# A change to a kernel

A Trainium2 kernel in raw Bass. Each change is traced through the code before it is run; then its result is given, and at the end why.

## The inputs

The reference program's inputs, by name, type and shape:

~~~text
x: float32 [32, 56, 128]
ctx_768: float32 [32, 1500, 96]
g_xattn: float32 [1]
g_ffn: float32 [1]
L0_xattn_Wq: float32 [128, 128]
L0_xattn_bq: float32 [128]
L0_xattn_Wk: float32 [96, 128]
L0_xattn_bk: float32 [128]
L0_xattn_Wv: float32 [96, 128]
L0_xattn_bv: float32 [128]
L0_xattn_Wo: float32 [128, 128]
L0_xattn_bo: float32 [128]
L0_ffn_Wg: float32 [128, 8]
L0_ffn_bg: float32 [8]
L0_ffn_W1: float32 [8, 128, 512]
L0_ffn_b1: float32 [8, 512]
L0_ffn_W2: float32 [8, 512, 128]
L0_ffn_b2: float32 [8, 128]
~~~

## The kernel

This version passes the check below. Parts that the changes do not touch are left out, as marked.

~~~python
from contextlib import ExitStack
import concourse.bass as bass
from concourse import mybir
F32 = mybir.dt.float32
F32R = mybir.dt.float32r
ALU = mybir.AluOpType
ACT = mybir.ActivationFunctionType
AX_X = mybir.AxisListType.X
P = 128
def gated_xattn_moe(nc, x, ctx, g_xattn, g_ffn, Wq, bq, Wk, bk, Wv, bv, Wo, bo,
                    Wg, bg, W1, b1, W2, b2, out):
    B, NQ, D = x.shape
    _, NK, KD = ctx.shape
    HEADS = 16
    HD = D // HEADS
    SCALE = float(HD) ** -0.5
    LN_EPS, GATE_EPS = 1e-5, 1e-12
    KT = 12
    KP = NK // KT
    HQ = HEADS * NQ
    HALF = HQ // 2
    SIDE = P // 2
    CR = KD + 1
    GT = 4
    NG = KT // GT
    CK = GT * KP
    MT = HQ // P
    MN = MT * NG
    PAIRS = HEADS // 2
    PQ = 2 * NQ
    VW = 32
    J, R = 4, 2
    TOK = B * NQ
    TT = TOK // P
    NE, HID = W1.shape[0], W1.shape[2]
    SL = HID // P
    NU = NE * SL
    CH = TOK // HALF
# ... lines 39 to 45 stand in the diff
            return stack.enter_context(nc.sbuf_tensor(name, shape, dt))
        def psum(name, shape):
            return stack.enter_context(nc.psum_tensor(name, shape, F32))
        def sem(name):
            return stack.enter_context(nc.semaphore(name))
        x1_dram = nc.dram_tensor("x1_scratch", [TOK, D], F32, kind="Internal").ap()
        scores_ps = psum("scores_ps", [P, 2, 2, 512])
        prep_ps = psum("prep_ps", [P, 2, 512])
        pv_ps = psum("pv_ps", [P, 512])
        misc_ps = psum("misc_ps", [P, 512])
        ident = sb("ident", [P, P])
# ... lines 57 to 63 left out
        wv_rows = sb("wv_rows", [CR, D])
        wo = sb("wo", [P, D])
        gate_in = sb("gate_in", [P, 2])
        gate_tanh = sb("gate_tanh", [P, 2])
        bo_b = sb("bo_b", [NQ, D])
        bo_gated = sb("bo_gated", [NQ, D])
        wg = sb("wg", [P, NE])
# ... lines 71 to 83 stand in the diff
        ctxT = sb("ctxT", [CR, KT, KP])
        key_h = sb("key_h", [P, KT, KP], F32R)
        key_l = sb("key_l", [P, KT, KP], F32R)
        maxT = sb("maxT", [MT, P], F32R)
        keys = sb("keys", [P, 2, 2, 2, KT, KP], F32R)
# ... lines 89 to 95 left out
        val_all = sb("val_all", [P, 2, KT, PAIRS, VW])
# ... lines 97 to 100 left out
        x1 = [sb(f"x1_{k}", [NQ, D]) for k in range(2)]
# ... lines 102 to 107 left out
        xn2 = sb("xn2", [NQ, D])
# ... lines 109 to 112 left out
        heads = sb("heads", [NQ, D])
        headsT = sb("headsT", [P, NQ])
# ... lines 115 to 123 stand in the diff
        lmax = sb("lmax", [P, TT])
        lexp = sb("lexp", [P, TT, NE])
# ... lines 126 to 139 stand in the diff
        x1_loaded = sem("x1_loaded")
        out_stored = sem("out_stored")
# ... lines 142 to 144 left out
        tanh_ready = sem("tanh_ready")
# ... lines 146 to 152 stand in the diff
        ln_rstd = [sem(f"ln{n}_rstd") for n in (1, 2)]
        ln_done = [sem(f"ln{n}_done") for n in (1, 2)]
        xn_transposed = sem("xn_transposed")
        xnT_copied = sem("xnT_copied")
# ... lines 157 to 172 left out
        maxT_ready = sem("maxT_ready")
# ... lines 174 to 176 left out
        scored = sem("scored")
        exp_done = sem("exp_done")
        pv_done = sem("pv_done")
        acc_copied = sem("acc_copied")
        acc_transposed = sem("acc_transposed")
        den_ready = sem("den_ready")
        heads_ready = sem("heads_ready")
# ... lines 184 to 187 left out
        x1_ready = sem("x1_ready")
# ... lines 189 to 196 stand in the diff
        gates_transposed = sem("gates_transposed")
# ... lines 198 to 207 stand in the diff
        x1_b = x1_dram.rearrange("(b q) d -> b q d", q=NQ)
# ... lines 209 to 227 left out
        def _(sp):
            sp.dma_start(x_res[0][:], x[0]).then_inc(x_res_loaded[0], 16)
            sp.dma_start(nat[0][:, :, 0:KD], ctx_v[0]).then_inc(nat_loaded[0], 16)
            sp.wait_ge(early_loaded, EARLY_LOADS * 16)
            sp.wait_ge(nat_loaded[0], 16)
            sp.dma_start(x_res[1][:], x[1]).then_inc(x_res_loaded[1], 16)
            sp.dma_start(nat[1][:, :, 0:KD], ctx_v[1]).then_inc(nat_loaded[1], 16)
            for dst, src in ((gate_in[:, 0:1], row(g_xattn).to_broadcast([P, 1])),
# ... lines 236 to 243 stand in the diff
                sp.dma_start(nat[k][:, :, 0:KD], ctx_v[b]).then_inc(nat_loaded[k], 16)
            def copy_keys(b, k):
                sp.wait_ge(k_l_ready, NG * b + NG)
                if not (isinstance(b, int) and b < 2):
                    sp.wait_ge(scored, KT * b - KT)
                halves = (slice(0, SIDE), slice(SIDE, P))
# ... lines 250 to 272 left out
            def main(b, k, ahead, more):
                c, m = b + 1, 1 - k
                if more:
                    load_ctx(b + 3, m)
                if ahead >= 1:
                    copy_keys(c, m)
                if not is_first(b):
                    store(b - 1, m)
                if more:
# ... lines 282 to 300 stand in the diff
            for n in range(4):
                sp.wait_ge(y_ready, n + 1)
                tiles = slice(4 * n, min(4 * n + 4, TT))
                sp.dma_start(out_tok[:, tiles], tok[:, tiles]).then_inc(out_stored, 16)
            sp.wait_ge(out_stored, 64)
        @block.gpsimd
        def _(pool):
            nc.gpsimd.memset(ident[:], 0.0).then_inc(blanks_ready, 1)
# ... lines 309 to 370 left out
            for n, rows in ((0, slice(SIDE, P)), (1, slice(0, SIDE))):
# ... lines 372 to 375 left out
                nc.gpsimd.memset(val[k][:, :, :, HD * 2:VW], 1.0).then_inc(ones_ready, 1)
# ... lines 377 to 387 stand in the diff
                    residual_bias(b + 1, 1 - k, is_first(b))
# ... lines 389 to 402 stand in the diff
                             (wk_rows[0:KD, :], Wk), (wk_rows[KD:CR, :], row(bk)),
                             (wv_rows[0:KD, :], Wv), (wv_rows[KD:CR, :], row(bv))):
                act.dma_start(dst, src).then_inc(early_loaded, 16)
            def copy_ctx(b, g):
                act.wait_ge(ctx_transposed, NG * b + g + 1)
                nc.scalar.activation(ctxT[:, GT * g:GT * g + GT, :],
                                     prep_ps[0:CR, g % 2, 0:CK].rearrange("c (t p) -> c t p", p=KP),
                                     ACT.Copy).then_inc(ctx_copied, 1)
            def key_high(b, g):
# ... lines 412 to 414 left out
                src = prep_ps[:, 1 - g % 2, 0:CK].rearrange("c (t p) -> c t p", p=KP)
                tiles = slice(GT * g, GT * g + GT)
# ... lines 417 to 436 left out
            def finish_acc(b):
                act.wait_ge(pv_done, KT * b + KT)
                nc.scalar.activation(acc[:].rearrange("p r a q -> p (r a q)"), pv_ps[:, 0:R * PQ],
                                     ACT.Copy).then_inc(acc_copied, 1)
            def finish_heads(b):
                act.wait_ge(heads_transposed, b + 1)
                nc.scalar.activation(headsT[:], misc_ps[:, 0:NQ], ACT.Copy).then_inc(headsT_copied, 1)
            def tokens_high(b):
                act.wait_ge(x2_transposed, b + 1)
                nc.scalar.activation(x2_h[:, bass.ds(b * NQ, NQ)], misc_ps[:, 0:NQ], ACT.Copy
                                     ).then_inc(x2_h_ready, 1)
# ... lines 448 to 457 left out
            act.wait_ge(late_loaded, LATE_LOADS * 16)
# ... lines 459 to 466 stand in the diff
            copy_max(0)
            copy_q(1)
            key_high(1, 2)
            def main(b, k, ahead):
                c, d, m, first = b + 1, b + 2, 1 - k, is_first(b)
                for t in range(KT):
                    act.wait_ge(scored, KT * b + t + 1)
                    if not (first and t < 2):
                        act.wait_ge(pv_done, KT * b + t - 1)
                    nc.scalar.activation(prob[t % 2][:].rearrange("p (n q) -> p n q", n=2),
                                         scores_ps[0:KP, t % 2, :, 0:HALF], ACT.Exp,
                                         scale=SCALE).then_inc(exp_done, 1)
# ... lines 479 to 494 left out
                    if ahead >= 2:
# ... lines 496 to 498 left out
                            copy_xnT(d)
# ... lines 500 to 521 stand in the diff
            def norm_stats(n, src, b):
                nc.vector.bn_stats(stats[n][:], src).then_inc(ln_stats[n], 1)
                dve.wait_ge(ln_stats[n], b + 1)
            def norm_var(n):
                nc.vector.bn_aggr(mean_var[n][:], stats[n][:]).then_inc(ln_var[n], 1)
            def norm_apply(n, dst, src, b):
                dve.wait_ge(ln_rstd[n], b + 1)
                nc.vector.tensor_scalar(dst, src, mean_var[n][:, 0:1], rstd[n][:], ALU.subtract, ALU.mult
                                        ).then_inc(ln_done[n], 1)
            def key_low(b, g):
                dve.wait_ge(k_h_ready, NG * b + g + 1)
                tiles = slice(GT * g, GT * g + GT)
# ... lines 534 to 549 left out
            def normalise(b):
                v = misc_ps[0:NQ, :].rearrange("q (r a j w) -> q r a j w", r=R, a=2, j=J)
                dve.wait_ge(acc_transposed, b + 1)
                nc.vector.reciprocal(den_inv[:].rearrange("q (n a) -> q n a", a=1),
                                     misc_ps[0:NQ, :].rearrange("q (n w) -> q n w", w=VW)[:, :, 2 * HD:2 * HD + 1]
                                     ).then_inc(den_ready, 1)
                dve.wait_ge(den_ready, b + 1)
                for a in range(2):
                    for r in range(R):
                        o = heads[:].rearrange("q (r j a d) -> q r a j d", r=R, j=J, a=2)[:, r, a]
                        d = den_inv[:].rearrange("q (r a j w) -> q r a j w", r=R, a=2, w=1)[:, r, a]
                        ins = nc.vector.tensor_tensor(o, v[:, r, a, :, HD * a:HD * a + HD],
                                                      d.to_broadcast([NQ, J, HD]), ALU.mult)
                ins.then_inc(heads_ready, 1)
            def residual(b, k):
                dve.wait_ge(projected, b + 1)
                dve.wait_ge(x_bo_ready, b + 1)
                nc.vector.scalar_tensor_tensor(out=x1[k][:], in0=misc_ps[0:NQ, 0:D], scalar=gate_tanh[0:NQ, 0:1],
                                               in1=x_bo[k][:], op0=ALU.mult, op1=ALU.add).then_inc(x1_ready, 1)
                dve.wait_ge(x1_ready, b + 1)
                norm_stats(1, x1[k][:], b)
            def tokens_low(b):
                dve.wait_ge(x2_h_ready, b + 1)
                cols = bass.ds(b * NQ, NQ)
                nc.vector.tensor_tensor(x2_l[:, cols], misc_ps[:, 0:NQ], x2_h[:, cols].bitcast(F32), ALU.subtract
                                        ).then_inc(x2_l_ready, 1)
# ... lines 576 to 599 left out
            nc.vector.tensor_scalar(bo_gated[:], bo_b[:], gate_tanh[0:NQ, 0:1], None, ALU.mult).then_inc(bo_ready, 1)
# ... lines 601 to 604 left out
            dve.wait_ge(late_loaded, LATE_LOADS * 16)
# ... lines 606 to 615 stand in the diff
                    if not first:
                        if t == 5:
                            residual(b - 1, m)
                            if ahead == 0:
# ... lines 620 to 625 stand in the diff
                        if ahead >= 1 and 1 <= t <= 7:
                            if t == 7 and n == 1 and ahead >= 2:
                                load_stats(d, k)
                            reduce_chunk(c, NG * (t - 1) + n)
                            if t == 5 and n == 0 and not first:
                                norm_var(1)
                            if t == 7 and n == 1 and ahead >= 2:
                                norm_var(0)
                    if ahead >= 1 and t == 7:
                        negate_max(c)
                    if not first and t == 8:
                        tokens_low(b - 1)
                    if ahead >= 2:
                        if t == 8:
                            norm_apply(0, xn[:], x_res[k][:], d)
                        if t == 10:
                            key_low(d, 0)
                            key_low(d, 1)
# ... lines 644 to 706 stand in the diff
                w = min(4, TT - 4 * n)
                tiles = tok[:, 4 * n:4 * n + w, :].rearrange("p t d -> p (t d)")
                nc.vector.scalar_tensor_tensor(out=tiles, in0=scores_ps[:, n // 2, n % 2, 0:w * P],
                                               scalar=gate_tanh[:, 1:2], in1=tiles,
                                               op0=ALU.mult, op1=ALU.add).then_inc(y_ready, 1)
        @block.tensor
        def _(pe):
            mm = nc.tensor.matmul
# ... lines 715 to 789 left out
            def value_tile(b, k, t, first):
# ... lines 791 to 795 left out
                for r in range(R):
                    for j in range(J):
                        p = J * r + j
                        last = mm(pv_ps[VW * j:VW * j + VW, r * PQ:(r + 1) * PQ], val[k][:, t, p, :],
# ... lines 800 to 802 left out
            def transpose_acc(b):
                for r in range(R):
                    for a in range(2):
                        n = 2 * r + a
                        last = nc.tensor.transpose(misc_ps[0:NQ, n * P:(n + 1) * P], acc[:, r, a, :], ident[:])
                last.then_inc(acc_transposed, 1)
            def transpose_heads(b):
                nc.tensor.transpose(misc_ps[:, 0:NQ], heads[:], ident[0:NQ, 0:NQ]).then_inc(heads_transposed, 1)
# ... lines 811 to 816 stand in the diff
            pe.wait_ge(ones_ready, 2)
            ctx_transpose(0, 0, 0)
            ctx_transpose(0, 0, 1)
            pe.wait_ge(ln_done[0], 1)
# ... lines 821 to 827 left out
            for n in range(MN):
# ... lines 829 to 834 left out
                mm(scores_ps[:, (n % 4) // 2, n % 2, 0:CK],
                   q_h[0][:].rearrange("p h q -> p (h q)")[:, n // NG * P:(n // NG + 1) * P],
                   key_h[:, GT * g:GT * g + GT, :], start=True, stop=True).then_inc(max_scored, 1)
# ... lines 838 to 842 left out
                        ctx_transpose(1, 1, g)
# ... lines 844 to 850 stand in the diff
            project_keys(1, 1)
            transpose_xn(1)
            pe.wait_ge(xnT_copied, 3)
            pe.wait_ge(neg_max_ready, 1)
            max_row(0)
            pe.wait_ge(maxT_ready, 1)
# ... lines 857 to 859 left out
            def main(b, k, ahead):
                c, d, m, first = b + 1, b + 2, 1 - k, is_first(b)
                for t in range(KT):
# ... lines 863 to 871 left out
                    if ahead >= 2 and t == 10:
                        project_keys(d, 0)
                    if not first:
                        if t == 2:
                            pe.wait_ge(acc_copied, b)
                            if ahead >= 1:
# ... lines 878 to 883 stand in the diff
                            pe.wait_ge(ln_done[1], b)
                            if ahead >= 1:
                                pe.wait_ge(val_copied, NG * c + NG)
                    if ahead == 1 and t == 8:
                        ready_for_max(b, first)
                    if ahead >= 2 and t == 10:
                        pe.wait_ge(ln_done[0], d + 1)
                        pe.wait_ge(maxT_ready, c + 1)
# ... lines 892 to 906 left out
                    if ahead >= 2:
# ... lines 908 to 916 left out
                        if t == 11:
                            project_q(d)
# ... lines 919 to 990 stand in the diff
                                               sumT[:, t * P:(t + 1) * P], ident[:])
                last.then_inc(y_transposed, 1)
# ... lines 993 to 1012 left out
~~~

## The check

Each version is built for the chip and then run in the instruction-level simulator with its race detector on. The run must end, and the outputs must be finite and agree with the reference within bounds. A version can fail by a data race, a semaphore race, a deadlock, NaN or inf, wrong values, a read of memory that it has not written, or a refusal by the build. The simulator fills memory that was never written with NaN and refuses most reads of bytes that still belong to an earlier tile. The race detector takes semaphore waits and drains, with what follows from them, as order. Queue order serves between TensorE's matmuls and transposes, except in the row-tile case below; on another engine it does not order a compute instruction's write after an earlier compute instruction's read, whatever the distance. It also counts as data races, when nothing orders them, two engines on one PSUM bank and 32-partition quadrant, reads included; two matmuls from different row tiles of one tiling mode into one bank and quadrant; and two Pool instructions in which different Q7 cores both read or both write the same 16 partitions, the cores being counted from each operand's start partition. A wait on an engine's compute instruction covers its earlier compute instructions. Most reads of SBUF or PSUM bytes last written under another tensor's name are refused, padding included.

## Change 1, to the kernel above

~~~diff
--- before.py
+++ after.py
@@ -39,7 +39,11 @@
     TOP = 2
     VALUE_STEPS = (0, 5, 6)
     GATE_STEPS = 19
-    EARLY_LOADS, LATE_LOADS = 6, 9
+    GATED = TT // 2
+    SLOTS = 4
+    LAG = 3
+    STAGES = 3
+    EARLY_LOADS, LATE_LOADS = 6, 8
     assert KT * KP == NK and MT * P == HQ and TT * P == TOK and CH * HALF == TOK and D == P
     with ExitStack() as stack:
         def sb(name, shape, dt=F32):
@@ -71,13 +75,10 @@
         wg_h = sb("wg_h", [P, NE], F32R)
         wg_l = sb("wg_l", [P, NE], F32R)
         bg_b = sb("bg_b", [P, NE])
-        w1 = sb("w1", [P, NE, HID])
-        b1_rows = sb("b1_rows", [NU, P])
-        b1_c = sb("b1_c", [P, NU])
-        w2 = sb("w2", [P, NU, D])
-        b2_r = sb("b2_r", [2 * NE, D])
-        b2_h = sb("b2_h", [2 * NE, D], F32R)
-        b2_l = sb("b2_l", [2 * NE, D], F32R)
+        w1_h = sb("w1_h", [P, NE, HID], F32R)
+        w1_l = sb("w1_l", [P, NE, HID], F32R)
+        b_rows = sb("b_rows", [NU + NE, P])
+        b_cols = sb("b_cols", [P, NU + NE])
         lower = sb("lower", [P, NE, NE])
         expert_pick = sb("expert_pick", [2 * NE, NE, P], F32R)
         nat = [sb(f"nat{k}", [KP, KT, CR]) for k in range(2)]
@@ -115,9 +116,18 @@
         x2_h = sb("x2_h", [P, TOK], F32R)
         x2_l = sb("x2_l", [P, TOK], F32R)
         keys_flat = keys[:].rearrange("p a b c t n -> p (a b c t n)")
-        w1_h = keys_flat[:, 0:NE * HID].rearrange("p (e h) -> p e h", e=NE)
-        w1_l = keys_flat[:, NE * HID:2 * NE * HID].rearrange("p (e h) -> p e h", e=NE)
+        w2_hl = keys_flat[:, 0:2 * NU * D].rearrange("p (e a s d) -> p e a s d", e=NE, a=2, s=SL)
+        w2_early = 2 * KT * KP * 2 // (2 * HID)
+        gelu_hl = keys_flat[:, 2 * NU * D:2 * NU * D + 2 * SLOTS * HALF]
+        gelu_h, gelu_l = (gelu_hl[:, n * SLOTS * HALF:(n + 1) * SLOTS * HALF].rearrange("p (s q) -> p s q", s=SLOTS)
+                          for n in range(2))
+        val0_flat = val_all[:, 0].rearrange("p t a d -> p (t a d)")
+        gelu = val0_flat[:, 0:SLOTS * HALF].rearrange("p (s q) -> p s q", s=SLOTS)
+        scaled_out = val0_flat[:, SLOTS * HALF:(SLOTS + 2) * HALF].rearrange("p (s q) -> p s q", s=2)
+        gate_rows = val_all[:, 1].rearrange("p t a d -> p (t a d)")[:, 0:2 * HALF].rearrange("p (s q) -> p s q", s=2)
+        gate_hl = sb("gate_hl", [P, TT, 2 * NE], F32R)
         tok = sb("tok", [P, TT, D])
+        stage = tok[:].rearrange("p t d -> p (t d)")[:, 0:STAGES * HID].rearrange("p (n h) -> p n h", n=STAGES)
         sumT = sb("sumT", [P, TOK])
         gT2 = sb("gT2", [2 * NE, TOK], F32R)
         logit = sb("logit", [P, TT, NE])
@@ -126,14 +136,11 @@
         lsum = sb("lsum", [P, TT])
         gates = sb("gates", [P, TT, NE])
         rank = sb("rank", [P, TT, NE])
-        cmp_gt = sumT[:, 0:HALF * 2].rearrange("p (t n) -> p t n", t=TT)
-        cmp_eq = sumT[:, HALF * 2:].rearrange("p (t n) -> p t n", t=TT)
-        gate_hl = key_h[:].rearrange("p t n -> p (t n)")[:, 0:TT * 2 * NE].rearrange("p (t e) -> p t e", t=TT)
-        gelu, gated = (val_all[:, k].rearrange("p t a d -> p (t a d)")[:, 0:3 * HALF]
-                       .rearrange("p (n q) -> p n q", n=3) for k in range(2))
+        cmp_gt = sumT[:, HALF * 2:HALF * 3].rearrange("p (t n) -> p t n", t=GATED)
+        cmp_eq = sumT[:, HALF * 3:].rearrange("p (t n) -> p t n", t=GATED)
         early_loaded = sem("early_loaded")
         late_loaded = sem("late_loaded")
-        w_loaded = sem("w_loaded")
+        stage_loaded = [sem(f"stage_loaded{n}") for n in range(STAGES)]
         nat_loaded = [sem(f"nat_loaded{k}") for k in range(2)]
         x_res_loaded = [sem(f"x_res_loaded{k}") for k in range(2)]
         x1_stored = [sem(f"x1_stored{k}") for k in range(2)]
@@ -146,7 +153,7 @@
         weights_split = sem("weights_split")
         wq_ready = sem("wq_ready")
         bo_ready = sem("bo_ready")
-        b1_transposed = sem("b1_transposed")
+        b_transposed = sem("b_transposed")
         ln_stats = [sem(f"ln{n}_stats") for n in (1, 2)]
         ln_var = [sem(f"ln{n}_var") for n in (1, 2)]
         ln_eps = [sem(f"ln{n}_eps") for n in (1, 2)]
@@ -189,8 +196,8 @@
         x2_transposed = sem("x2_transposed")
         x2_h_ready = sem("x2_h_ready")
         x2_l_ready = sem("x2_l_ready")
-        w1_h_ready = sem("w1_h_ready")
-        w1_split = sem("w1_split")
+        w_h_ready = sem("w_h_ready")
+        w_split = sem("w_split")
         logits_done = sem("logits_done")
         gate_step = sem("gate_step")
         gate_exp = sem("gate_exp")
@@ -198,10 +205,13 @@
         gates_copied = sem("gates_copied")
         hidden_done = sem("hidden_done")
         gelu_done = sem("gelu_done")
+        gelu_h_ready = sem("gelu_h_ready")
+        gelu_l_ready = sem("gelu_l_ready")
         spread_done = sem("spread_done")
-        gated_done = sem("gated_done")
+        spread_copied = sem("spread_copied")
+        multiplied = sem("multiplied")
+        scaled = sem("scaled")
         summed = sem("summed")
-        sum_copied = sem("sum_copied")
         y_transposed = sem("y_transposed")
         y_ready = sem("y_ready")
         ctx_v = ctx.rearrange("b (p t) c -> b p t c", t=KT)
@@ -236,8 +246,7 @@
                              (gate_in[:, 1:2], row(g_ffn).to_broadcast([P, 1])),
                              (bo_b[:], row(bo).to_broadcast([NQ, D])),
                              (wo[:], Wo), (wg[:], Wg), (bg_b[:], row(bg).to_broadcast([P, NE])),
-                             (b1_rows[:], b1.rearrange("e (s p) -> (e s) p", p=P)),
-                             (b2_r[0:NE, :], b2), (b2_r[NE:2 * NE, :], b2)):
+                             (b_rows[0:NU, :], b1.rearrange("e (s p) -> (e s) p", p=P)), (b_rows[NU:, :], b2)):
                 sp.dma_start(dst, src).then_inc(late_loaded, 16)
             def load_ctx(b, k):
                 sp.wait_ge(ctx_transposed, NG * b - NG)
@@ -282,19 +291,36 @@
                     load_x(b + 3, m)
                 if ahead >= 1:
                     place_max(c, m)
+            def load_weights(i):
+                if i >= STAGES:
+                    sp.wait_ge(w_split, i - STAGES + 1)
+                src = W1[i:i + 1].rearrange("e d (s h) -> d (e s) h", s=SL) if i < NE else \
+                    W2[i - NE:i - NE + 1].rearrange("e (s p) d -> p (e s) d", p=P)
+                sp.dma_start(stage[:, i % STAGES].rearrange("p (s h) -> p s h", s=SL), src
+                             ).then_inc(stage_loaded[i % STAGES], 16)
             load_ctx(2, 0)
             copy_keys(0, 0)
             place_max(0, 0)
             load_x(2, 0)
             main(0, 0, 2, True)
-            sp.dma_start(w1[:], W1.rearrange("e d h -> d e h")).then_inc(w_loaded, 16)
-            sp.dma_start(w2[:], W2.rearrange("e (s p) d -> p (e s) d", p=P)).then_inc(w_loaded, 16)
+            for i in range(STAGES):
+                load_weights(i)
             with sp.Fori(0, (B - 4) // 2) as i:
                 main(2 * i + 1, 1, 2, True)
                 main(2 * i + 2, 0, 2, True)
-            for b in range(B - 3, B):
-                main(b, b % 2, min(2, B - 1 - b), False)
+            main(B - 3, 1, 2, False)
+            for i in range(3, 6):
+                load_weights(i)
+            main(B - 2, 0, 1, False)
+            for i in range(6, 9):
+                load_weights(i)
+            main(B - 1, 1, 0, False)
+            for i in range(9, 14):
+                load_weights(i)
             store(B - 1, 1)
+            for i in range(14, 2 * NE):
+                load_weights(i)
+            sp.wait_ge(w_split, 2 * NE)
             for k in range(2):
                 sp.wait_ge(x1_stored[k], 16 * (B // 2))
             sp.dma_start(tok[:], x1_tok).then_inc(x1_loaded, 16)
@@ -377,11 +403,23 @@
             pool.wait_ge(ones_ready, 8)
             pool.wait_ge(bo_ready, 1)
             residual_bias(0, 0, True)
+            def split_weights(i):
+                n = i % STAGES
+                high, low = (w1_h[:, i], w1_l[:, i]) if i < NE else \
+                    (w2_hl[:, i - NE, a].rearrange("p s d -> p (s d)") for a in range(2))
+                pool.wait_ge(stage_loaded[n], 16 * (i // STAGES + 1))
+                nc.gpsimd.tensor_copy(high, stage[:, n]).then_inc(w_h_ready, 1)
+                pool.wait_ge(w_h_ready, i + 1)
+                nc.gpsimd.tensor_tensor(out=low, in0=stage[:, n], in1=high.bitcast(F32),
+                                        op=ALU.subtract).then_inc(w_split, 1)
             def main(b, k, ahead):
                 if ahead >= 1:
                     if not is_first(b):
                         pool.wait_ge(scored, KT * b)
                     diagonals(b + 1, 1 - k)
+                if isinstance(b, int) and b >= B - 3:
+                    for e in (0, 1, 2) if b == B - 3 else (3, 4, 5) if b == B - 2 else (6, 7):
+                        split_weights(e)
                 if not is_first(b):
                     root(1, b)
                 if ahead >= 1:
@@ -389,14 +427,14 @@
                 if ahead >= 2:
                     root(0, b + 3)
             batches(pool, main)
+            pool.wait_ge(scored, KT * (B - 1))
+            for e in range(4):
+                split_weights(NE + e)
             root(1, B)
-            pool.wait_ge(scored, KT * B)
-            pool.wait_ge(w_loaded, 32)
-            for e in range(NE):
-                nc.gpsimd.tensor_copy(w1_h[:, e], w1[:, e]).then_inc(w1_h_ready, 1)
-                pool.wait_ge(w1_h_ready, e + 1)
-                nc.gpsimd.tensor_tensor(out=w1_l[:, e], in0=w1[:, e], in1=w1_h[:, e].bitcast(F32),
-                                        op=ALU.subtract).then_inc(w1_split, 1)
+            for e in range(4, NE):
+                if e == w2_early:
+                    pool.wait_ge(scored, KT * B)
+                split_weights(NE + e)
         @block.scalar
         def _(act):
             for dst, src in ((wq[:, 0, :], Wq), (bq_c[:, 0:1], column(bq)),
@@ -459,8 +497,8 @@
             nc.scalar.activation(gate_tanh[:], gate_in[:], ACT.Tanh).then_inc(tanh_ready, 1)
             for g in range(NG):
                 copy_ctx(1, g)
-            act.wait_ge(b1_transposed, 1)
-            nc.scalar.activation(b1_c[:], misc_ps[:, 0:NU], ACT.Copy).then_inc(xnT_copied, 1)
+            act.wait_ge(b_transposed, 1)
+            nc.scalar.activation(b_cols[:], misc_ps[:, 0:NU + NE], ACT.Copy).then_inc(xnT_copied, 1)
             key_high(1, 0)
             key_high(1, 1)
             copy_xnT(1)
@@ -500,22 +538,41 @@
                         if t == 11:
                             key_high(d, 2)
                             copy_q(d)
+                if ahead == 1:
+                    gate_exps(0)
+            def gate_exps(part):
+                act.wait_ge(gate_step, GATE_STEPS * part + 3)
+                tiles = slice(GATED * part, GATED * part + GATED)
+                nc.scalar.activation(lexp[:, tiles], logit[:, tiles], ACT.Exp).then_inc(gate_exp, 1)
             batches(act, main)
-            finish_acc(B - 1)
-            finish_heads(B - 1)
-            tokens_high(B - 1)
-            act.wait_ge(gate_step, 3)
-            nc.scalar.activation(lexp[:], logit[:], ACT.Exp).then_inc(gate_exp, 1)
-            with act.Fori(0, CH) as n:
+            def gelu_high(n, u):
+                act.wait_ge(gelu_done, NU * n + u + 1)
+                if not (isinstance(n, int) and NU * n + u < SLOTS):
+                    act.wait_ge(multiplied, NU * n + u + 1 - SLOTS)
+                nc.scalar.activation(gelu_h[:, u % SLOTS, :], gelu[:, u % SLOTS, :], ACT.Copy
+                                     ).then_inc(gelu_h_ready, 1)
+            def chunk(n):
+                begin = isinstance(n, int)
+                if begin:
+                    finish_acc(B - 1)
                 for u in range(NU):
                     act.wait_ge(hidden_done, NU * n + u + 1)
-                    if u >= 3:
-                        act.wait_ge(gated_done, NU * n + u - 2)
-                    nc.scalar.activation(gelu[:, u % 3, :], scores_ps[:, (u % 4) // 2, u % 2, 0:HALF], ACT.Gelu,
-                                         bias=b1_c[:, u:u + 1]).then_inc(gelu_done, 1)
-                act.wait_ge(summed, NU * n + NU)
-                nc.scalar.activation(sumT[:, bass.ds(n * HALF, HALF)], pv_ps[:, 0:HALF],
-                                     ACT.Copy).then_inc(sum_copied, 1)
+                    if not (begin and u < SLOTS):
+                        act.wait_ge(gelu_l_ready, NU * n + u + 1 - SLOTS)
+                    nc.scalar.activation(gelu[:, u % SLOTS, :], scores_ps[:, (u % 4) // 2, u % 2, 0:HALF], ACT.Gelu,
+                                         bias=b_cols[:, u:u + 1]).then_inc(gelu_done, 1)
+                    if not (begin and u == 0):
+                        gelu_high(n, u - 1)
+                    if begin and u == 1:
+                        finish_heads(B - 1)
+                    if begin and u == 4:
+                        tokens_high(B - 1)
+                    if begin and u == 8:
+                        gate_exps(1)
+            chunk(0)
+            with act.Fori(1, CH) as n:
+                chunk(n)
+            gelu_high(CH - 1, NU - 1)
         @block.vector
         def _(dve):
             H0, H1 = slice(0, SIDE), slice(SIDE, P)
@@ -606,10 +663,8 @@
             nc.vector.tensor_copy(expert_pick[:], sumT[0:2 * NE, 0:NE * P].rearrange("g (e p) -> g e p", e=NE)
                                   ).then_inc(weights_split, 1)
             nc.vector.tensor_copy(wg_h[:], wg[:]).then_inc(weights_split, 1)
-            nc.vector.tensor_copy(b2_h[:], b2_r[:]).then_inc(weights_split, 1)
-            dve.wait_ge(weights_split, 3)
+            dve.wait_ge(weights_split, 2)
             nc.vector.tensor_tensor(wg_l[:], wg[:], wg_h[:].bitcast(F32), ALU.subtract).then_inc(weights_split, 1)
-            nc.vector.tensor_tensor(b2_l[:], b2_r[:], b2_h[:].bitcast(F32), ALU.subtract).then_inc(weights_split, 1)
             def main(b, k, ahead):
                 c, d, m, first = b + 1, b + 2, 1 - k, is_first(b)
                 for t in range(KT):
@@ -620,6 +675,8 @@
                                 norm_var(1)
                         if t == 6:
                             norm_apply(1, xn2[:], x1[m][:], b - 1)
+                    if ahead == 0 and t == 4:
+                        copy_gates(0, lambda n: prep_ps[:, n])
                     for n in range(NG):
                         if t == 2 and n == 2 and not first:
                             normalise(b - 1)
@@ -644,63 +701,125 @@
                         if t == 11:
                             key_low(d, 2)
                             split_q(d)
+                if ahead == 1:
+                    for i in range(GATE_STEPS):
+                        gate(0, i)
+            def gate(part, i):
+                if i == 0:
+                    dve.wait_ge(logits_done, part + 1)
+                else:
+                    dve.wait_ge(gate_step, GATE_STEPS * part + i)
+                t = slice(GATED * part, GATED * part + GATED)
+                lo, ex, ga, ra, ma, su = (v[:, t] for v in (logit, lexp, gates, rank, lmax, lsum))
+                def over_experts(v):
+                    return v.rearrange("p (t a) -> p t a", a=1).to_broadcast([P, GATED, NE])
+                if i == 0:
+                    ins = nc.vector.tensor_tensor(
+                        lo, misc_ps[:, 0:GATED * NE].rearrange("p (t e) -> p t e", e=NE),
+                        bg_b[:].rearrange("p (a e) -> p a e", a=1).to_broadcast([P, GATED, NE]), ALU.add)
+                elif i == 1:
+                    ins = nc.vector.reduce_max(ma, lo, AX_X)
+                elif i == 2:
+                    ins = nc.vector.tensor_tensor(lo, lo, over_experts(ma), ALU.subtract)
+                elif i == 3:
+                    dve.wait_ge(gate_exp, part + 1)
+                    ins = nc.vector.reduce_sum(su, ex, AX_X)
+                elif i == 4:
+                    ins = nc.vector.reciprocal(ma, su)
+                elif i == 5:
+                    ins = nc.vector.tensor_tensor(ga, ex, over_experts(ma), ALU.mult)
+                elif i in (6, 7):
+                    other = ga.rearrange("p t (a f) -> p t a f", a=1).to_broadcast([P, GATED, NE, NE])
+                    mine = ga.rearrange("p t (e a) -> p t e a", a=1).to_broadcast([P, GATED, NE, NE])
+                    ins = nc.vector.tensor_tensor(
+                        (cmp_gt if i == 6 else cmp_eq).rearrange("p t (e f) -> p t e f", f=NE),
+                        other, mine, ALU.is_gt if i == 6 else ALU.is_equal)
+                elif i == 8:
+                    ins = nc.vector.tensor_tensor(
+                        cmp_eq, cmp_eq, lower[:].rearrange("p e f -> p (e f)").rearrange("p (a n) -> p a n", a=1)
+                        .to_broadcast([P, GATED, NE * NE]), ALU.mult)
+                elif i == 9:
+                    ins = nc.vector.tensor_tensor(cmp_gt, cmp_gt, cmp_eq, ALU.add)
+                elif i == 10:
+                    ins = nc.vector.reduce_sum(ra, cmp_gt.rearrange("p t (e f) -> p t e f", f=NE), AX_X)
+                elif i == 11:
+                    ins = nc.vector.tensor_scalar(ra, ra, TOP - 0.5, None, ALU.is_lt)
+                elif i == 12:
+                    ins = nc.vector.tensor_tensor(ga, ga, ra, ALU.mult)
+                elif i == 13:
+                    ins = nc.vector.reduce_sum(su, ga, AX_X)
+                elif i == 14:
+                    ins = nc.vector.tensor_scalar(su, su, GATE_EPS, None, ALU.max)
+                elif i == 15:
+                    ins = nc.vector.reciprocal(ma, su)
+                elif i == 16:
+                    ins = nc.vector.tensor_tensor(ga, ga, over_experts(ma), ALU.mult)
+                elif i == 17:
+                    ins = nc.vector.tensor_copy(gate_hl[:, t, 0:NE], ga)
+                else:
+                    ins = nc.vector.tensor_tensor(gate_hl[:, t, NE:2 * NE], ga, gate_hl[:, t, 0:NE].bitcast(F32),
+                                                  ALU.subtract)
+                ins.then_inc(gate_step, 1)
+            def copy_gates(part, bank):
+                for n in range(2):
+                    first, w = (GATED * part + 4 * n) * P, (4, GATED - 4)[n] * P
+                    dve.wait_ge(gates_transposed, 2 * part + n + 1)
+                    nc.vector.tensor_copy(gT2[:, first:first + w], bank(n)[0:2 * NE, 0:w]).then_inc(gates_copied, 1)
             batches(dve, main)
-            normalise(B - 1)
-            residual(B - 1, 1)
-            norm_var(1)
-            norm_apply(1, xn2[:], x1[1][:], B - 1)
-            tokens_low(B - 1)
-            steps = [0]
-            def step(ins):
-                steps[0] += 1
-                ins.then_inc(gate_step, 1)
-                dve.wait_ge(gate_step, steps[0])
-            def over_experts(v):
-                return v.rearrange("p (t a) -> p t a", a=1).to_broadcast([P, TT, NE])
-            dve.wait_ge(logits_done, 1)
-            step(nc.vector.tensor_tensor(logit[:], misc_ps[:, 0:TT * NE].rearrange("p (t e) -> p t e", e=NE),
-                                         bg_b[:].rearrange("p (a e) -> p a e", a=1).to_broadcast([P, TT, NE]),
-                                         ALU.add))
-            step(nc.vector.reduce_max(lmax[:], logit[:], AX_X))
-            step(nc.vector.tensor_tensor(logit[:], logit[:], over_experts(lmax[:]), ALU.subtract))
-            dve.wait_ge(gate_exp, 1)
-            step(nc.vector.reduce_sum(lsum[:], lexp[:], AX_X))
-            step(nc.vector.reciprocal(lmax[:], lsum[:]))
-            step(nc.vector.tensor_tensor(gates[:], lexp[:], over_experts(lmax[:]), ALU.mult))
-            other = gates[:].rearrange("p t (a f) -> p t a f", a=1).to_broadcast([P, TT, NE, NE])
-            mine = gates[:].rearrange("p t (e a) -> p t e a", a=1).to_broadcast([P, TT, NE, NE])
-            gt = cmp_gt.rearrange("p t (e f) -> p t e f", f=NE)
-            eq = cmp_eq.rearrange("p t (e f) -> p t e f", f=NE)
-            step(nc.vector.tensor_tensor(gt, other, mine, ALU.is_gt))
-            step(nc.vector.tensor_tensor(eq, other, mine, ALU.is_equal))
-            step(nc.vector.tensor_tensor(cmp_eq, cmp_eq,
-                                         lower[:].rearrange("p e f -> p (e f)").rearrange("p (a n) -> p a n", a=1)
-                                         .to_broadcast([P, TT, NE * NE]), ALU.mult))
-            step(nc.vector.tensor_tensor(cmp_gt, cmp_gt, cmp_eq, ALU.add))
-            step(nc.vector.reduce_sum(rank[:], gt, AX_X))
-            step(nc.vector.tensor_scalar(rank[:], rank[:], TOP - 0.5, None, ALU.is_lt))
-            step(nc.vector.tensor_tensor(gates[:], gates[:], rank[:], ALU.mult))
-            step(nc.vector.reduce_sum(lsum[:], gates[:], AX_X))
-            step(nc.vector.tensor_scalar(lsum[:], lsum[:], GATE_EPS, None, ALU.max))
-            step(nc.vector.reciprocal(lmax[:], lsum[:]))
-            step(nc.vector.tensor_tensor(gates[:], gates[:], over_experts(lmax[:]), ALU.mult))
-            step(nc.vector.tensor_copy(gate_hl[:, :, 0:NE], gates[:]))
-            step(nc.vector.tensor_tensor(gate_hl[:, :, NE:2 * NE], gates[:], gate_hl[:, :, 0:NE].bitcast(F32),
-                                         ALU.subtract))
-            for n in range(4):
-                w = min(4, TT - 4 * n) * P
-                dve.wait_ge(gates_transposed, n + 1)
-                nc.vector.tensor_copy(gT2[:, 512 * n:512 * n + w], prep_ps[0:2 * NE, n % 2, 0:w]
-                                      ).then_inc(gates_copied, 1)
-            with dve.Fori(0, CH) as n:
+            def gelu_low(n, u):
+                dve.wait_ge(gelu_h_ready, NU * n + u + 1)
+                nc.vector.tensor_tensor(gelu_l[:, u % SLOTS, :], gelu[:, u % SLOTS, :],
+                                        gelu_h[:, u % SLOTS, :].bitcast(F32), ALU.subtract).then_inc(gelu_l_ready, 1)
+            def scale(n, e, cols):
+                dve.wait_ge(multiplied, SL * (NE * n + e + 1))
+                dve.wait_ge(spread_copied, NE * n + e + 1)
+                if not (isinstance(n, int) and NE * n + e < 2):
+                    dve.wait_ge(summed, NE * n + e - 1)
+                out_e = (pv_ps, misc_ps)[e % 2][:, 0:HALF]
+                nc.vector.scalar_tensor_tensor(out=scaled_out[:, e % 2, :], in0=out_e,
+                                               scalar=b_cols[:, NU + e % NE:NU + e % NE + 1],
+                                               in1=gate_rows[:, e % 2, :], op0=ALU.add, op1=ALU.mult).then_inc(scaled, 1)
+            def add(n, e, cols):
+                dve.wait_ge(scaled, NE * n + e + 1)
+                if e == 0:
+                    ins = nc.vector.tensor_copy(sumT[:, cols], scaled_out[:, 0, :])
+                else:
+                    ins = nc.vector.tensor_tensor(sumT[:, cols], sumT[:, cols], scaled_out[:, e % 2, :], ALU.add)
+                ins.then_inc(summed, 1)
+            def copy_spread(n, e):
+                dve.wait_ge(spread_done, NE * n + e + 1)
+                nc.vector.tensor_copy(gate_rows[:, e % 2, :], prep_ps[:, e % 2, 0:HALF]).then_inc(spread_copied, 1)
+            def chunk(n):
+                begin = isinstance(n, int)
+                tokens = bass.ds(n * HALF, HALF)
                 for u in range(NU):
-                    dve.wait_ge(gelu_done, NU * n + u + 1)
-                    if u % SL == 0:
-                        dve.wait_ge(spread_done, NE * n + u // SL + 1)
-                    if u >= 3:
-                        dve.wait_ge(summed, NU * n + u - 2)
-                    nc.vector.tensor_tensor(gated[:, u % 3, :], prep_ps[:, (u // SL) % 2, 0:HALF], gelu[:, u % 3, :],
-                                            ALU.mult).then_inc(gated_done, 1)
+                    if begin and u == 0:
+                        normalise(B - 1)
+                    if begin and u == 1:
+                        residual(B - 1, 1)
+                        norm_var(1)
+                    if begin and u == 3:
+                        norm_apply(1, xn2[:], x1[1][:], B - 1)
+                    gelu_low(n, u)
+                    if begin and u == 4:
+                        tokens_low(B - 1)
+                    e = (u - SL - 1) // SL if u % SL == 1 else (u - SL - 2) // SL
+                    cols = tokens if e >= 0 else bass.ds(n * HALF - HALF, HALF)
+                    if u % SL == 1 and not (begin and e < 0):
+                        scale(n, e, cols)
+                    if u % SL == 2 and not (begin and e < 0):
+                        add(n, e, cols)
+                    if u % SL == 3:
+                        copy_spread(n, u // SL)
+                    if begin and 5 <= u < 5 + GATE_STEPS:
+                        gate(1, u - 5)
+                if begin:
+                    copy_gates(1, lambda n: scores_ps[:, 0, n])
+            chunk(0)
+            with dve.Fori(1, CH) as n:
+                chunk(n)
+            scale(CH, -1, None)
+            add(CH, -1, slice(TOK - HALF, TOK))
             dve.wait_ge(x1_loaded, 16)
             for n in range(4):
                 dve.wait_ge(y_transposed, n + 1)
@@ -811,6 +930,20 @@
             def project(b):
                 pe.wait_ge(headsT_copied, b + 1)
                 mm(misc_ps[0:NQ, 0:D], headsT[:], wo[:], start=True, stop=True).then_inc(projected, 1)
+            def make_logits(part):
+                for t in range(GATED):
+                    o = misc_ps[:, t * NE:(t + 1) * NE]
+                    cols = slice((GATED * part + t) * P, (GATED * part + t + 1) * P)
+                    mm(o, x2_h[:, cols], wg_h[:], start=True, stop=False)
+                    mm(o, x2_h[:, cols], wg_l[:], start=False, stop=False)
+                    last = mm(o, x2_l[:, cols], wg_h[:], start=False, stop=True)
+                last.then_inc(logits_done, 1)
+            def transpose_gates(part, bank):
+                for t in range(GATED):
+                    last = nc.tensor.transpose(bank(t // 4)[0:2 * NE, (t % 4) * P:(t % 4 + 1) * P],
+                                               gate_hl[:, GATED * part + t, :].bitcast(F32), ident[:])
+                    if t in (3, GATED - 1):
+                        last.then_inc(gates_transposed, 1)
             def transpose_x2(b):
                 nc.tensor.transpose(misc_ps[:, 0:NQ], xn2[:], ident[0:NQ, 0:NQ]).then_inc(x2_transposed, 1)
             pe.wait_ge(consts_ready, 1)
@@ -844,7 +977,8 @@
                 if n == 10:
                     pe.wait_ge(late_loaded, LATE_LOADS * 16)
                     pe.wait_ge(val_copied, NG)
-                    nc.tensor.transpose(misc_ps[:, 0:NU], b1_rows[:], ident[0:NU, 0:NU]).then_inc(b1_transposed, 1)
+                    nc.tensor.transpose(misc_ps[:, 0:NU + NE], b_rows[:], ident[0:NU + NE, 0:NU + NE]
+                                        ).then_inc(b_transposed, 1)
             project_keys(1, 0)
             pe.wait_ge(xnT_copied, 2)
             pe.wait_ge(ln_done[0], 2)
@@ -878,6 +1012,7 @@
                                 pe.wait_ge(val_copied, NG * c + 1)
                             else:
                                 pe.wait_ge(x2_l_ready, b - 1)
+                                pe.wait_ge(gate_step, 1)
                         if t == 3:
                             pe.wait_ge(heads_ready, b)
                         if t == 7:
@@ -919,72 +1054,94 @@
                             project_keys(d, 2)
                     if ahead >= 1 and t == 8:
                         max_row(c)
+                    if ahead == 1 and t == 9:
+                        pe.wait_ge(maxT_ready, c + 1)
+                        pe.wait_ge(weights_split, 3)
+                        make_logits(0)
+                    if ahead == 0 and t == 3:
+                        pe.wait_ge(gate_step, GATE_STEPS)
+                        transpose_gates(0, lambda n: prep_ps[:, n])
             batches(pe, main)
             value_tile(B - 1, 1, KT - 1, False)
-            pe.wait_ge(acc_copied, B)
-            pe.wait_ge(x2_l_ready, B - 1)
-            transpose_acc(B - 1)
-            pe.wait_ge(heads_ready, B)
-            transpose_heads(B - 1)
-            project(B - 1)
-            pe.wait_ge(ln_done[1], B)
-            transpose_x2(B - 1)
-            pe.wait_ge(x2_l_ready, B)
-            pe.wait_ge(weights_split, 5)
-            for t in range(TT):
-                o = misc_ps[:, t * NE:(t + 1) * NE]
-                mm(o, x2_h[:, t * P:(t + 1) * P], wg_h[:], start=True, stop=False)
-                mm(o, x2_h[:, t * P:(t + 1) * P], wg_l[:], start=False, stop=False)
-                last = mm(o, x2_l[:, t * P:(t + 1) * P], wg_h[:], start=False, stop=True)
-            last.then_inc(logits_done, 1)
-            pe.wait_ge(gate_step, GATE_STEPS)
+            def hidden(n, u):
+                e, s = u // SL, u % SL
+                tokens = bass.ds(n * HALF, HALF)
+                o = scores_ps[:, (u % 4) // 2, u % 2, 0:HALF]
+                wh = w1_h[:, e, s * P:(s + 1) * P]
+                mm(o, wh, x2_h[:, tokens], start=True, stop=False)
+                mm(o, wh, x2_l[:, tokens], start=False, stop=False)
+                mm(o, w1_l[:, e, s * P:(s + 1) * P], x2_h[:, tokens], start=False, stop=True
+                   ).then_inc(hidden_done, 1)
+            def second(n, u):
+                e = (u // SL) % NE
+                pe.wait_ge(gelu_l_ready, NU * n + u + 1)
+                if isinstance(n, int) and n == 0 and u % SL == 0:
+                    pe.wait_ge(w_split, NE + e + 1)
+                    if e == 0:
+                        pe.wait_ge(acc_copied, B)
+                    if e == 1:
+                        pe.wait_ge(gate_step, GATE_STEPS + 1)
+                if u % SL == 0 and not (isinstance(n, int) and NE * n + e < 2):
+                    pe.wait_ge(scaled, NE * n + e - 1)
+                o = (pv_ps, misc_ps)[e % 2][:, 0:HALF]
+                s = u % SLOTS
+                high, low = (w2_hl[:, e, a, u % SL, :] for a in range(2))
+                mm(o, high, gelu_h[:, s, :], start=(u % SL == 0), stop=False)
+                mm(o, high, gelu_l[:, s, :], start=False, stop=False)
+                mm(o, low, gelu_h[:, s, :], start=False, stop=(u % SL == SL - 1)
+                   ).then_inc(multiplied, 1)
+            def chunk(n):
+                begin = isinstance(n, int)
+                for u in range(NU):
+                    if not (begin and u < 4):
+                        pe.wait_ge(gelu_done, NU * n + u - 3)
+                    if u % SL == 0 and not (begin and u < 2 * SL):
+                        pe.wait_ge(spread_copied, NE * n + u // SL - 1)
+                    if begin:
+                        if u == 0:
+                            pe.wait_ge(gates_copied, 2)
+                            pe.wait_ge(w_split, NE)
+                            pe.wait_ge(acc_copied, B)
+                            pe.wait_ge(x2_l_ready, B - 1)
+                        if u == 1:
+                            pe.wait_ge(heads_ready, B)
+                        if u == 4:
+                            pe.wait_ge(ln_done[1], B)
+                        if u == 6:
+                            pe.wait_ge(x2_l_ready, B)
+                    hidden(n, u)
+                    if u % SL == 0:
+                        mm(prep_ps[:, (u // SL) % 2, 0:HALF], expert_pick[:, u // SL, :],
+                           gT2[:, bass.ds(n * HALF, HALF)], start=True, stop=True).then_inc(spread_done, 1)
+                    if begin:
+                        if u == 0:
+                            transpose_acc(B - 1)
+                        if u == 1:
+                            transpose_heads(B - 1)
+                        if u == 2:
+                            project(B - 1)
+                        if u == 4:
+                            transpose_x2(B - 1)
+                        if u == 6:
+                            make_logits(1)
+                    if not (begin and u < LAG):
+                        second(n, u - LAG)
+                if begin:
+                    pe.wait_ge(gelu_done, NU - 2)
+                    pe.wait_ge(gate_step, 2 * GATE_STEPS)
+                    transpose_gates(1, lambda n: scores_ps[:, 0, n])
+                    pe.wait_ge(gates_copied, 4)
+            chunk(0)
+            with pe.Fori(1, CH) as n:
+                chunk(n)
             for n in range(4):
-                if n >= 2:
-                    pe.wait_ge(gates_copied, n - 1)
-                w = min(4, TT - 4 * n)
-                for t in range(4 * n, 4 * n + w):
-                    last = nc.tensor.transpose(prep_ps[0:2 * NE, n % 2, (t % 4) * P:(t % 4 + 1) * P],
-                                               gate_hl[:, t, :].bitcast(F32), ident[:])
-                last.then_inc(gates_transposed, 1)
-            pe.wait_ge(gates_copied, 4)
-            pe.wait_ge(w1_split, NE)
-            pe.wait_ge(w_loaded, 32)
-            with pe.Fori(0, CH) as n:
-                tokens = bass.ds(n * HALF, HALF)
-                def hidden(u):
-                    e, s = u // SL, u % SL
-                    o = scores_ps[:, (u % 4) // 2, u % 2, 0:HALF]
-                    wh = w1_h[:, e, s * P:(s + 1) * P]
-                    mm(o, wh, x2_h[:, tokens], start=True, stop=False)
-                    mm(o, wh, x2_l[:, tokens], start=False, stop=False)
-                    mm(o, w1_l[:, e, s * P:(s + 1) * P], x2_h[:, tokens], start=False, stop=True
-                       ).then_inc(hidden_done, 1)
-                def accumulate(u):
-                    mm(pv_ps[:, 0:HALF], w2[:, u, :], gated[:, u % 3, :], start=False, stop=(u == NU - 1)
-                       ).then_inc(summed, 1)
-                for u in range(NU):
-                    if u >= 4:
-                        pe.wait_ge(gelu_done, NU * n + u - 3)
-                    if u % SL == 0 and u >= 2 * SL:
-                        pe.wait_ge(gated_done, NU * n + u - SL)
-                    if u == 2:
-                        pe.wait_ge(gelu_done, NU * n + 1)
-                    hidden(u)
-                    if u % SL == 0:
-                        e = u // SL
-                        mm(prep_ps[:, e % 2, 0:HALF], expert_pick[:, e, :], gT2[:, tokens],
-                           start=True, stop=True).then_inc(spread_done, 1)
-                    if u == 2:
-                        mm(pv_ps[:, 0:HALF], b2_h[:], gT2[:, tokens], start=True, stop=False)
-                        mm(pv_ps[:, 0:HALF], b2_l[:], gT2[:, tokens], start=False, stop=False)
-                    if u >= 2:
-                        pe.wait_ge(gated_done, NU * n + u - 1)
-                        accumulate(u - 2)
-                for u in (NU - 2, NU - 1):
-                    pe.wait_ge(gated_done, NU * n + u + 1)
-                    accumulate(u)
-            for n in range(4):
-                pe.wait_ge(sum_copied, min(4, (4 * n + 4) * P // HALF + 1))
+                if n < 2:
+                    pe.wait_ge(gelu_done, CH * NU)
+                    pe.wait_ge(summed, NE * (CH - 1))
+                if n == 2:
+                    for u in range(-LAG, 0):
+                        second(CH, u)
+                    pe.wait_ge(summed, NE * CH)
                 w = min(4, TT - 4 * n)
                 for t in range(4 * n, 4 * n + w):
                     last = nc.tensor.transpose(scores_ps[:, n // 2, n % 2, (t % 4) * P:(t % 4 + 1) * P],
~~~

### Trace

1. Hunks in order.
- Constants: GATED, SLOTS=4, LAG=3, STAGES=3, LATE_LOADS 9 to 8.
- SBUF: `w1`, `w2`, `b2_*` go. `w1_h`/`w1_l` get their own space. `b_rows`/`b_cols` are new.
- Views: `w2_hl` and `gelu_hl` over `keys`; `gelu`, `scaled_out`, `gate_rows` over `val_all`; `stage` over `tok`; the cmp views in the upper half of `sumT`.
- Semaphores: `stage_loaded`, `w_split`, `gelu_h_ready`, `gelu_l_ready`, `spread_copied`, `multiplied`, `scaled`.
- SP: `load_weights` spread over the last batches. Pool: `split_weights`.
- ACT: bias columns, `gate_exps`, `gelu_high`, peeled `chunk(0)`, then the loop from 1.
- DVE: `gate` steps in two parts, `gelu_low`, `scale`, `add`, `copy_spread`, `copy_gates`, peeled chunk.
- PE: `make_logits`, `transpose_gates`, `hidden`, `second`, peeled chunk, and a new tail with lagged `second`.

2. Sizes. `range(2 * NE)` with experts (6,7) in the last batch gives NE=8. `u % SL == 3` with matching w2 sizes points to SL=4, so NU=32. The old cmp views ask 2*HALF = 64*TT, with TOK = 128*TT, so CH=4. TT=14, HALF=448, GATED=7 fit, and 7*64=448 fits the new cmp views. `tok` has 1792 columns and `stage` takes 1536. `val0_flat` has 3072 and 6*448=2688 are used. `gelu_hl` ends at 8192+3584=11776 of 96*KP. SBUF does not grow: two 16 KiB tensors leave and two arrive.

3. Late loads: two gates, `bo_b`, `wo`, `wg`, `bg_b`, two parts of `b_rows` make 8, equal to LATE_LOADS. `weights_split` now reaches 3: pick, `wg_h`, `wg_l`. PE waits for 3, so that agrees.

4. Does weight staging lock up? Load i waits `w_split >= i-2`. Loads 0..2 come after SP main(0), 3..5 after main(B-3), 6..8 after main(B-2), 9..13 after main(B-1). Pool splits 0..2, 3..5, 6..7 inside its last three mains, each needing only loads already issued or due before the corresponding SP main. Splits 8..11 come before `root(1, B)`. Load 14 comes after `store(B - 1, 1)`, which needs x1_ready from DVE u=1. Splits 12..15 come after root. No cycle. Reuse of a stage slot is closed by `sp.wait_ge(w_split, i - STAGES + 1)`, and of `tok` by `sp.wait_ge(w_split, 2 * NE)`.

5. Part 0 gates. `make_logits(0)` writes misc_ps at B-2, t=9, after `maxT_ready`. The following transpose_acc waits `gate_step, 1`. ACT waits gate_step 3, DVE's step 3 waits gate_exp 1, and the part's 19 steps match GATE_STEPS. `transpose_gates(0)` waits 19. The order holds. The waits inside ready_for_max are among lines left out.

6. chunk(0), first trips, as queues.
- PE u=0: hidden, spread, transpose_acc. DVE u=0: normalise, then gelu_low(0,0), needing gelu_h_ready 1.
- ACT issues gelu_high(0,0) at u=1, after Gelu(1), needing hidden_done 2. PE u=1 needs heads_ready from normalise, which DVE has already passed.
- DVE u=1: residual needs `projected`, PE u=2, which needs finish_heads at ACT u=1.
- PE u=4 needs ln_done from DVE u=3; PE u=6 needs x2_l_ready B from DVE u=4.
- DVE u=5: gelu_low(5), scale(0,0) with multiplied 4, gate(1,0) with logits_done 2, both from PE u=6. That trip moves.
- ACT u=8: gate_exps(1) needs gate_step 22, from DVE u=7, whose gelu_low needs gelu_h_ready 8, issued by ACT just before. It moves.

7. Slots in a middle trip. gelu_high(u) waits multiplied u-3, so second(u-4) has read the slot; gelu_low follows it by semaphore. Gelu(u) waits gelu_l_ready u-3. Bank reuse in `second` waits `scaled, NE*n+e-1`. The modded e=7 at u=-3..-1 never meets `u % SL == 0`, so the wrong count is not used. add(e) reads sumT after waiting scaled(e), issued behind add(e-1), and that wait covers the earlier add.

8. The last trip of chunk(0): does the one-step lag of gelu_high survive the peeled end? ACT calls `gelu_high(n, u - 1)` for u=1..31, so indices 0..30, and gelu_h_ready stands at 31 when chunk(0) ends. DVE at u=31 runs `dve.wait_ge(gelu_h_ready, NU * n + u + 1)`, which is 32. The 32nd increment is gelu_high(1, -1), in ACT's loop trip n=1, u=0, queued after that trip's Gelu, whose wait is `act.wait_ge(hidden_done, NU * n + u + 1)` = 33.

9. Who gives hidden_done 33? PE's hidden(1, 0), first of trip n=1. Before it, the end of PE chunk(0) runs `transpose_gates(1, ...)` and then `pe.wait_ge(gates_copied, 4)`. Part 0 gave 2. Counts 3 and 4 come from DVE's `copy_gates(1, ...)`, which stands after DVE's whole u loop, so behind gelu_low(0, 31).

10. The circle: DVE gelu_low(0,31) waits on ACT gelu_high(0,31); ACT is held in front of it by hidden_done 33; PE is held in front of hidden(1,0) by gates_copied 4; DVE's copies stand behind gelu_low(0,31). Could another increment break it? gelu_h_ready has one incrementer; hidden_done has only `hidden`, 32 calls in chunk(0); the trailing `gelu_high(CH - 1, NU - 1)` is after the loop. Nothing does. PE does reach that wait: its last second is (0, 28), needing gelu_l_ready 29; gelu_done 30 and gate_step 38 (DVE u=23) are met.

11. Remaining places. `transpose_gates(1)` writes scores banks of u=28, 29 after gelu_done 30, so those reads are over. `bass.ds(n * HALF - HALF, HALF)` with n=0 is built but not used. The rearrange `e d (s h) -> d (e s) h` joins a size-one e with s; whether the builder allows it is not shown in the printed lines, a small risk of refusal. The two gelu halves in `keys` are written only after hidden_done, so behind all score reads on PE.

12. Weighing. No race or unwritten read was found on the way. The wait circle at the end of chunk(0) is independent of timing and of the derived sizes. The forecast is a hang of DVE, ACT and PE at the boundary between chunk 0 and chunk 1, with a builder refusal over the rearrange as a distant second.

Verdict before the run: it deadlocks (chance of passing: 3 in 100).

### Result

The version deadlocked.

~~~text
DeadlockException: Deadlock detected!
simulate(): machine quiescent with 9 timeline(s) still parked — deadlock:
  Core 0: PE waits for DVE, DVE waits for ACT, ACT waits for PE.
  The program has branches, so an instruction said to be still to come may never run.
  Core 0: PE is stuck at I-4830 (RegisterMove, just after kernel.py:943): gates_copied (Sem174) is 2 and must be >= 4. DVE I-2354 (TensorCopy, kernel.py:767) would add 1, but comes 2 instructions after I-2350, where DVE is stuck; 1 more instruction would add to it.
  Core 0: DVE is stuck at I-2350 (TensorTensor, kernel.py:771): gelu_h_ready (Sem177) is 31 and must be >= 32. ACT I-1256 (Activation, kernel.py:552) would add 1, but comes 3 instructions after I-1249, where ACT is stuck; 32 more instructions would add to it.
  Core 0: ACT is stuck at I-1249 (RegisterAlu, just before kernel.py:562): hidden_done (Sem175) is 32 and must be >= 33. PE I-4854 (Matmult, kernel.py:1073) would add 1, but comes 8 instructions after I-4830, where PE is stuck; 31 more instructions would add to it.
  Core 0: PL is stuck at I-5253 (EventSemaphore, just after kernel.py:413): barrier_Pool_Activation_PE_DVE_SP_gather (Sem96) is 0 and must be >= 4. SP I-5250 (Drain, just after kernel.py:330) would add 1, but comes 5 instructions after I-263, where SP is 
~~~

## Trying a fix

Steps 8 to 10 found this circle: gates_copied is 2 of 4 at PE, gelu_h_ready 31 of 32 at DVE, hidden_done 32 of 33 at ACT. Moving `copy_gates(1, ...)` before `gelu_low(0, 31)` breaks it while keeping the one-step lag at the loop boundary.

~~~diff
--- before.py
+++ after.py
@@ -801,4 +801,6 @@
                     if begin and u == 3:
                         norm_apply(1, xn2[:], x1[1][:], B - 1)
+                    if begin and u == NU - 1:
+                        copy_gates(1, lambda n: scores_ps[:, 0, n])
                     gelu_low(n, u)
                     if begin and u == 4:
@@ -814,6 +816,4 @@
                     if begin and 5 <= u < 5 + GATE_STEPS:
                         gate(1, u - 5)
-                if begin:
-                    copy_gates(1, lambda n: scores_ps[:, 0, n])
             chunk(0)
             with dve.Fori(1, CH) as n:
~~~

PE's second gate transposes need only `gelu_l_ready` 29, `gelu_done` 30 and `gate_step` 38, all met before DVE's last `gelu_low` of chunk 0. The copies then raise `gates_copied` to 4, PE issues hidden(1, 0), and ACT reaches gelu_high(1, -1). No count or space total changes, and the banks copied differ from those the last two Gelus read. The main risk is a second fault in the later chunks or the tail, which no run has reached. Chance of passing: 77 in 100.

The patched version passed the check.

The pass confirms that the circle was the fault and that no second one lay behind it in the simulator; the patched version was not run on a chip. The patch cures and drops no part of the change; the last `gelu_low` of chunk 0 now follows both copies. "need only" is false: `second(0, 28)` also waits for `w_split` 16 and `scaled` 6, both met in time. Peeling trip 1 too, with `gelu_high(0, 31)` ahead of it and not repeated in it, would break the circle as well, provided that its `begin` tests stay false; no run shows this.

## Why change 1 failed

Each engine works through its waits in program order, so an increment queued behind a wait cannot help to meet that wait; the messages show each missing increment behind the instruction at which its own engine is stuck. The old kernel finished all gate copies before its chunk loop and had no lagged high part. The Trainium skill's page "Debugging Trainium Hangs" lists an unsatisfiable set of semaphore waits as a cause of hangs, so a chip would hang too.

The trace in hindsight. Steps 8 to 10 decided it, and they hold. Step 4 rested partly on `store` and `root`, whose bodies are left out, and step 5 left the waits inside `ready_for_max` open; the pass shows no hang there. Step 11's doubt about the rearrange `e d (s h) -> d (e s) h` is settled: the program was built and simulated, and the patched version keeps that line and passes. The pass also supports the slot and bank orders of steps 7 and 11 in the simulator; for a chip they are not run.

To carry over. When a software-pipelined loop has its first trip peeled and an engine issues one stage a step late, take each wait at the end of the peeled trip and check that its last increment is not queued in the next trip behind a wait that needs, directly or through other engines, something that the waiting engine still owes.
